# A change to a kernel

A Trainium2 kernel in raw Bass. Each change is traced through the code before it is run; then its result is given, and at the end why.

## The inputs

From the reference program:

~~~python
kernel_name = 'mk_seq_postln_d1_jaxref_r4_cb6094'
_drawn_inputs = setup_inputs
def setup_inputs(seed: int=0):
    np.random.seed(seed)
    _w = jnp.asarray
    def _L0_attn_setup():
        import jax, jax.numpy as jnp
        import numpy as np
        B, T, D = (4, 1024, 256)
        def _rmsnorm(y, w):
            return y * jax.lax.rsqrt(jnp.mean(y * y, axis=-1, keepdims=True) + 1e-06) * w
        key = jax.random.key(seed)
        ks = jax.random.split(key, 6)
        std = np.sqrt(2.0 / D).astype(np.float32)
        return {'x': jax.random.normal(ks[0], (B, T, D), dtype=jnp.float32), 'Wr': jax.random.normal(ks[1], (D, D), dtype=jnp.float32) * std, 'Wk': jax.random.normal(ks[2], (D, D), dtype=jnp.float32) * std, 'Wv': jax.random.normal(ks[3], (D, D), dtype=jnp.float32) * std, 'Wo': jax.random.normal(ks[4], (D, D), dtype=jnp.float32) * std, 'decay': jnp.ones((D,), dtype=jnp.float32) * 0.99, 'ln_w': jnp.ones((D,), dtype=jnp.float32)}
    _L0_attn_in = _L0_attn_setup()
    def _L0_ffn_setup():
        import jax, jax.numpy as jnp
        import numpy as np
        def _binarize(w):
            alpha = jax.lax.stop_gradient(jnp.mean(jnp.abs(w), axis=1, keepdims=True))
            bw = alpha * jnp.sign(w)
            return w + jax.lax.stop_gradient(bw - w)
        key = jax.random.key(seed)
        k1, k2, k3, k4, k5 = jax.random.split(key, 5)
        D, H = (256, 1024)
        x = jax.random.normal(k1, (64, 196, D), dtype=jnp.float32)
        w1 = jax.random.normal(k2, (H, D), dtype=jnp.float32) * 0.02
        b1 = jax.random.normal(k3, (H,), dtype=jnp.float32) * 0.02
        w2 = jax.random.normal(k4, (D, H), dtype=jnp.float32) * 0.02
        b2 = jax.random.normal(k5, (D,), dtype=jnp.float32) * 0.02
        return {'x': x, 'w1': w1, 'b1': b1, 'w2': w2, 'b2': b2}
    _L0_ffn_in = _L0_ffn_setup()
    _d = {'L0_attn_x': _L0_attn_in['x'], 'L0_attn_Wr': _L0_attn_in['Wr'], 'L0_attn_Wk': _L0_attn_in['Wk'], 'L0_attn_Wv': _L0_attn_in['Wv'], 'L0_attn_Wo': _L0_attn_in['Wo'], 'L0_attn_decay': _L0_attn_in['decay'], 'L0_attn_ln_w': _L0_attn_in['ln_w'], 'L0_ffn_w1': _L0_ffn_in['w1'], 'L0_ffn_b1': _L0_ffn_in['b1'], 'L0_ffn_w2': _L0_ffn_in['w2'], 'L0_ffn_b2': _L0_ffn_in['b2']}
    _x0 = _d['L0_attn_x']
    _d['L0_attn_x'] = jax.random.normal(jax.random.fold_in(jax.random.key(seed), 1), (8, 2048, 256), dtype=_x0.dtype)
    del _x0
    return _d
def setup_inputs(seed=0):
    import zlib
    import numpy as np
    out = dict(_drawn_inputs(seed))
    spreads = {'L0_attn_decay': (0.9900000095367432, 0.2), 'L0_attn_ln_w': (1.0, 0.2)}
    factors = {'L0_ffn_b1': 8.0, 'L0_ffn_b2': 2.923}
    for name, (base, spread) in spreads.items():
        noise = np.random.default_rng([zlib.crc32(name.encode()), seed]).standard_normal(out[name].shape)
        drawn = base * np.exp(spread * noise) if base else spread * noise
        out[name] = jnp.asarray(drawn.astype(out[name].dtype))
    for name, factor in factors.items():
        out[name] = (out[name] * factor).astype(out[name].dtype)
    return out
~~~

## The kernel

This version passes the check below. Parts that the changes do not touch are left out, as marked.

~~~python
import concourse.bass as bass
from concourse import mybir
from contextlib import ExitStack
P = 128
def postln_layer_kernel(nc, x, Wr, Wk, Wv, Wo, decay, ln_w, w1, b1, w2, b2, out):
    fp32, fp16, bf16 = mybir.dt.float32, mybir.dt.float16, mybir.dt.bfloat16
    ALU, ACT, AX = mybir.AluOpType, mybir.ActivationFunctionType, mybir.AxisListType
    B, T, D = x.shape
    H = w1.shape[0]
    CH = 512
    CPB = T // CH
    NCH = B * CPB
    TT = CH // P
    DC = D // P
    HC = H // P
# ... lines 16 to 27 left out
    with ctx:
        def sb(name, shape, dt=fp32):
            return ctx.enter_context(nc.sbuf_tensor(name, shape, dt))
        def sem(name):
            return ctx.enter_context(nc.semaphore(name))
# ... lines 33 to 46 left out
        alpha2_row = sb("alpha2_row", [P, TT // 2, D])
# ... lines 48 to 55 left out
        w1_in = sb("w1_in", [P, HC, D])
        w2_in = sb("w2_in", [P, DC, H])
        w1_sgn = sb("w1_sgn", [P, HC, D], fp16)
# ... lines 59 to 74 left out
        x_hi, x_lo = x_t[:, 0], x_t[:, 1]
# ... lines 76 to 89 left out
        ms = sb("ms", [P, TT])
# ... lines 91 to 100 left out
        x1_st = sb("x1_st", [P, 2, TT, D], fp16)
        x1_t = sb("x1_t", [P, 2, TT, DC, P], fp16)
        x1_hi, x1_lo = x1_t[:, 0], x1_t[:, 1]
        hid = sb("hid", [P, HC, CH])
# ... lines 105 to 110 left out
        z_neg = sb("z_neg", [P, TT])
        z_shift = sb("z_shift", [P, TT])
        warm = sb("warm", [P, 1])
        neg_one = sb("neg_one", [P, 1])
# ... lines 115 to 122 stand in the diff
        ps_s = ctx.enter_context(nc.psum_tensor("ps_s", [P, CH], fp32))
        f1_bank = [ps_f[:, 0, :], ps_f[:, 1, :], ps_r[:, 2, :]]
        NF = len(f1_bank)
        proj_bank = [ps_o[:, 0, :], ps_o[:, 1, :], ps_f[:, 0, :]]
# ... lines 127 to 133 stand in the diff
        ps_womax = ps_f[:, 0, 0:2]
        ps_arow = ps_s[:, CH - D:CH]
        w_max_16 = w_max[:, :].bitcast(bf16)[:, 1::2]
        s_proj_in = [sem(f"proj_in_s{n}") for n in range(3)]
        s_wo_in, s_w1_in, s_w2_in = (sem(n) for n in ("wo_in_s", "w1_in_s", "w2_in_s"))
        s_decay_in, s_lnw_in, s_b1_in, s_b2_in = (sem(n) for n in ("decay_in_s", "lnw_in_s", "b1_in_s", "b2_in_s"))
        s_zeroed, s_ident, s_const = sem("zeroed_s"), sem("ident_s"), sem("const_s")
        s_wmax, s_wsum = sem("wmax_s"), sem("wsum_s")
        s_setup_pe, s_setup_ev, s_setup_v, s_setup_a = (sem(n) for n in ("setup_pe", "setup_ev", "setup_v", "setup_a"))
        s_sgn, s_sgn2, s_ready = sem("sgn_s"), sem("sgn2_s"), sem("weights_ready_s")
        s_w1T, s_w2T = sem("w1T_s"), sem("w2T_s")
        s_winv, s_wscl, s_proj_hi, s_alpha = sem("winv_s"), sem("wscl_s"), sem("proj_hi_s"), sem("alpha_s")
        s_clip = sem("clip_s")
        s_lnw, s_wo_hi = sem("lnw_s"), sem("wo_hi_s")
        s_passed = [sem("passed_pool_s"), sem("passed_dve_s")]
        s_x_in = [sem(f"x_in_s{n}") for n in range(CPB)]
        s_xscl, s_xun = sem("xscl_s"), sem("xun_s")
        s_xtmp = sem("xtmp_s")
        s_tx, s_xh, s_xl, s_xt = sem("tx_s"), sem("xh_s"), sem("xl_s"), sem("xt_s")
        s_proj, s_r, s_kg, s_kvg = sem("proj_s"), sem("r_s"), sem("kg_s"), sem("kvg_s")
        s_scan, s_y, s_ysq, s_ysqs = sem("scan_s"), sem("y_s"), sem("ysq_s"), sem("ysqs_s")
        s_yq, s_yq2, s_yscl, s_yinv2, s_yh, s_yl = (sem(n) for n in (
            "yq_s", "yq2_s", "yscl_s", "yinv2_s", "yh_s", "yl_s"))
        s_bounds, s_xbounds = sem("bounds_s"), sem("xbounds_s")
        s_sums, s_root = sem("sums_s"), sem("root_s")
        s_o, s_ms, s_rms, s_u = sem("o_s"), sem("ms_s"), sem("rms_s"), sem("u_s")
        s_ust, s_umv, s_uve, s_urstd = sem("ust_s"), sem("umv_s"), sem("uve_s"), sem("urstd_s")
        s_x1, s_t1, s_x1h, s_x1l, s_x1t = sem("x1_s"), sem("t1_s"), sem("x1h_s"), sem("x1l_s"), sem("x1t_s")
        s_hh_odd = sem("hh_odd_s")
        s_issued = sem("issued_s")
        s_f1, s_gelu, s_hh, s_hl = sem("f1_s"), sem("gelu_s"), sem("hh_s"), sem("hl_s")
        s_f2, s_zmul, s_x1b, s_zadd = sem("f2_s"), sem("zmul_s"), sem("x1b_s"), sem("zadd_s")
        s_diag, s_arow = sem("diag_s"), sem("arow_s")
        s_hidden = sem("hidden_s")
        s_xsq, s_xroot = sem("xsq_s"), sem("xroot_s")
        s_zst, s_zmv, s_zve, s_zrstd, s_zout = sem("zst_s"), sem("zmv_s"), sem("zve_s"), sem("zrstd_s"), sem("zout_s")
        s_uneg, s_ushift = sem("uneg_s"), sem("ushift_s")
        s_zneg, s_zshift = sem("zneg_s"), sem("zshift_s")
        s_stored = [sem(f"stored_s{n}") for n in range(CPB)]
        def stand_alone(eng):
            eng.sem_inc(s_passed[eng is nc.vector], 1)
        def steps_of(eng, prologue, step):
            prologue()
            with eng.Fori(0, B - 1) as b:
                for j in range(CPB):
                    step(b * CPB + j, b, j, NCH)
            for j in range(CPB):
                step((B - 1) * CPB + j, B - 1, j, CPB - j)
# ... lines 182 to 185 left out
        def tile_groups(left):
            n = HC // 2 if left > 2 else 1
            return [slice(h, h + n) for h in range(0, HC, n)]
        POOL_TILES = [1, 3]
        ACT_TILES = [h for h in range(HC) if h not in POOL_TILES]
        pairs = [slice(h, h + 2) for h in range(0, HC, 2)]
        block = ctx.enter_context(nc.Block())
        @block.sync
        def _(sp):
# ... lines 195 to 207 left out
            sp.dma_start(w1_in[:, :, :], w1.rearrange("(c p) d -> p c d", p=P)).then_inc(s_w1_in, 16)
            sp.dma_start(w2_in[:, :, :], w2.rearrange("(c p) h -> p c h", p=P)).then_inc(s_w2_in, 16)
# ... lines 210 to 212 left out
            sp.dma_start(b2_row[:, :, :], b2.rearrange("(o n d) -> o n d", o=1, n=1).to_broadcast(
                [P, TT, D])).then_inc(s_b2_in, 16)
            load(3, 0, 3)
            sp.wait_ge(s_sgn, 1)
            sp.dma_start(w1T[:, :, :, :].rearrange("p hc dc t -> p (hc dc) t"),
                         w1_sgn[:, :, :].rearrange("p hc d -> p (hc d)"), transpose=True).then_inc(s_w1T, 16)
# ... lines 219 to 224 left out
            def step(i, b, j, left):
# ... lines 226 to 228 left out
                if left > 2:
# ... lines 230 to 232 left out
                    transpose(x1_t, x1_st).then_inc(s_x1t, 16)
# ... lines 234 to 243 left out
            for n in range(CPB):
                sp.wait_ge(s_stored[n], 16 + 16 * B + (16 if n == CPB - 1 else 0))
        @block.tensor
        def _(pe):
# ... lines 248 to 253 left out
            def TX(c, b, j, first=False, slot=0):
                if not first:
                    pe.wait_ge(s_kg, DC * c)
                    pe.wait_ge(s_kvg, DC * c)
                pe.wait_ge(s_x_in[j], 16 * b + 16)
                transposes(x_bank[slot][:, 0:DC, :], x_in[j], c).then_inc(s_tx, 1)
            def R(c, first, looped=True, ecs=range(DC), slot=0, ms=range(3)):
# ... lines 261 to 264 left out
                for ec in ecs:
                    for m in ms:
                        if m == 0 and (ec or slot):
                            pe.wait_ge(s_kg, DC * c + ec)
                        if m == 1 and (ec or slot):
                            pe.wait_ge(s_kvg, DC * c + ec)
                        if m == 2 and (ec or not first):
                            pe.wait_ge(s_r, DC * c + ec)
                        if m == 2 and not ec and looped:
                            pe.wait_ge(s_gelu, HC * c - 2 * HC + 6)
# ... lines 275 to 290 left out
            def O(c, k, last_chunk=False):
                dst = o_last if last_chunk else o_tok
                if k < 2:
                    pe.wait_ge(s_ysqs, c + 1)
# ... lines 295 to 320 left out
            def T1(c, j, first):
                pe.wait_ge(s_x1, TT * c + TT)
                if not first:
                    pe.wait_ge(s_gelu, HC * c)
                transposes(ps_f[:, :, :], res[j], c).then_inc(s_t1, 1)
            def F1(c, left, tiles=range(HC), moved=False, gates=2, sums_of=None):
# ... lines 327 to 330 left out
                for hc in tiles:
                    if hc == 0 and moved:
                        pe.wait_ge(s_gelu, HC * c)
                    if hc == NF - 1:
                        pe.wait_ge(s_r, DC * c + DC * min(left, gates))
                    if hc >= NF:
                        pe.wait_ge(s_gelu, HC * c + hc - NF + 1)
                    if sums_of is not None:
                        pe.wait_ge(s_ysqs, sums_of + 1)
                        pe.wait_ge(s_yq, sums_of + 1)
                        if left > 3:
                            pe.wait_ge(s_xtmp, sums_of + 3)
# ... lines 343 to 351 left out
            def sum_xbound(c):
                pe.wait_ge(s_xsq, c + 1)
                nc.tensor.matmul(ps_bounds[:, DC:DC + 1], ones_16[:, :], bounds_16[:, DC:DC + 1], start=True,
                                 stop=True).then_inc(s_xbounds, 1)
            def sum_bounds(c, left):
# ... lines 357 to 361 left out
                if left > 3:
                    pe.wait_ge(s_xtmp, c + 2)
                nc.tensor.matmul(ps_bounds[:, 0:n], ones_16[:, :], bounds_16[:, 0:n], start=True,
                                 stop=True).then_inc(s_bounds, 1)
            def sum_wmax(dst, m, n, maxima):
                pe.wait_ge(s_wmax, maxima)
                nc.tensor.matmul(dst, ones_16[:, :], w_max_16[:, m:m + n], start=True,
                                 stop=True).then_inc(s_wsum, 1)
            def F2(c, left, pieces):
# ... lines 371 to 375 left out
                for tiles, hcs in pieces:
                    for hc in hcs:
                        if tiles[0] == 0:
                            pe.wait_ge(s_hl, HC * c + hc + 1)
# ... lines 380 to 386 left out
            def F2_last(c):
                pe.wait_ge(s_zmul, 2 * c)
                for hc in range(HC):
                    pe.wait_ge(s_hl, HC * c + hc + 1)
# ... lines 391 to 416 left out
            def prologue():
# ... lines 418 to 420 left out
                for n in range(3):
                    proj_transposes(n)
                    if n == 0:
                        pe.wait_ge(s_xtmp, 1)
                        sum_wmax(ps_wmax[:, 0:1], 0, 1, 1)
                    if n == 1:
                        pe.wait_ge(s_wscl, 1)
                        sum_wmax(ps_wmax[:, 1:2], 1, 1, 2)
                for n in range(TT):
                    nc.tensor.transpose(ps_f[:, 1, 0:P], ident[:, :], ident[:, :])
                R(0, True, looped=False, ecs=(0,), ms=(0,))
                pe.wait_ge(s_wscl, 2)
                sum_wmax(ps_wmax[:, 2:3], 2, 1, 3)
                R(0, True, looped=False, ecs=(0,), ms=(1,))
                pe.wait_ge(s_wscl, 3)
                sum_xbound(1)
                R(0, True, looped=False, ecs=(0,), ms=(2,))
                wo_transposes()
# ... lines 439 to 469 stand in the diff
                if left > 2:
                    F2(i, left, [((0, 2), range(0, HC))] + odd)
                elif left > 1:
                    F2(i, left, [((0, 2), range(0, 2))])
                    T1(i + 1, (j + 1) % CPB, False)
# ... lines 475 to 477 left out
                if left > 1:
                    F1(i + 1, left - 1, range(0, 2), left > 2)
                if left > 2:
                    pe.wait_ge(s_ms, i + 2)
                    sum_bounds(i + 2, left)
                    F1(i + 1, left - 1, range(2, 3), True)
# ... lines 484 to 488 left out
                    if left > 3:
                        R(i + 3, False)
                elif left > 1:
                    F1(i + 1, left - 1, range(2, HC))
            steps_of(pe, prologue, step)
        @block.scalar
        def _(act):
            def xh(c, j, slot=0):
                act.wait_ge(s_tx, c + 1)
                act.wait_ge(s_xscl, c + 1)
                nc.scalar.activation(flat(x_split[slot][0]), banks(x_bank[slot][:, 0:DC, :]), ACT.Copy,
                                     scale=x_scl[:, j, 0:1]).then_inc(s_xh, 1)
            def r_gates(c, j, ecs=range(DC)):
                act.wait_ge(s_xun, c + 1)
                for ec in ecs:
# ... lines 504 to 515 stand in the diff
                act.wait_ge(s_xscl, c + 1)
                act.wait_ge(s_xt, 16 * c - 32)
                nc.scalar.activation(x_st[:, 0], x_in[j][:, :, :], ACT.Copy,
                                     scale=x_scl[:, j, 0:1]).then_inc(s_xh, 1)
            def x1h_rows(c, j):
                act.wait_ge(s_x1, TT * c + TT)
                act.wait_ge(s_x1t, 16 * c)
                nc.scalar.activation(x1_st[:, 0], res[j][:, :, :], ACT.Copy, scale=X1S).then_inc(s_x1h, 1)
            def x1h(c, nth):
                act.wait_ge(s_t1, nth)
                nc.scalar.activation(flat(x1_hi), banks(ps_f[:, :, :]), ACT.Copy, scale=X1S).then_inc(s_x1h, 1)
            def gelu(c, tiles=range(HC)):
                for hc in tiles:
                    act.wait_ge(s_f1, HC * c + hc + 1)
                    nc.scalar.activation(hid[:, hc, :], f1_bank[hc % NF], ACT.Gelu,
                                         bias=b1c[:, hc:hc + 1],
                                         scale=f1_scale[:, hc:hc + 1]).then_inc(s_gelu, 1)
# ... lines 533 to 539 stand in the diff
                nc.scalar.activation(x_sq[:, :, :], x_in[j][:, :, :], ACT.Square,
                                     accum_out=bounds[:, DC:DC + 1]).then_inc(s_xsq, 1)
            def norm1(c, b, j):
                act.wait_ge(s_ushift, c)
                act.wait_ge(s_stored[j], 16 * b + 16)
                for tt in range(TT):
                    nc.scalar.activation(res[j][:, tt, :], u[:, tt, :], ACT.Identity, bias=u_shift[:, tt:tt + 1],
                                         scale=u_rstd[:, tt:tt + 1]).then_inc(s_x1, 1)
# ... lines 548 to 558 left out
            def hh(c, part):
                act.wait_ge(s_gelu, HC * c + part.stop)
                nc.scalar.activation(hid_hi[:, part, :], hid[:, part, :], ACT.Copy,
                                     scale=hid_scale[:, :]).then_inc(s_hh, part.stop - part.start)
# ... lines 563 to 569 left out
            act.wait_ge(s_setup_v, 1)
# ... lines 571 to 577 left out
            def clip_table(n):
                cols = slice(n * CH, (n + 1) * CH)
                for dc in range(DC):
                    nc.scalar.activation(clip_g[:, dc, cols], steps[:, cols], ACT.Exp, bias=log_clip[:, :],
                                         scale=dec_c[:, 2, dc:dc + 1]).then_inc(s_setup_a, 1)
            def wo_split_hi():
                act.wait_ge(s_setup_pe, 4)
                act.wait_ge(s_lnw, 1)
                for dc in range(DC):
                    nc.scalar.activation(wo_hi[:, dc, :], ps_f[:, 1, dc * D:(dc + 1) * D], ACT.Copy,
                                         scale=lnw_scl[:, dc:dc + 1]).then_inc(s_wo_hi, 1)
            def signs(src, dst, landed, done_s):
                act.wait_ge(landed, 16)
                nc.scalar.activation(dst[:, :, :], src[:, :, :], ACT.Sign).then_inc(done_s, 1)
# ... lines 592 to 603 stand in the diff
                for n in range(TT // 2):
                    nc.scalar.activation(alpha2_row[:, n, :], ps_arow, ACT.Copy)
            def prologue():
                proj_split_hi(0)
                proj_split_hi(1)
                act.wait_ge(s_setup_a, 2)
                act.wait_ge(s_const, 1)
                clip_table(0)
# ... lines 612 to 646 stand in the diff
                norm1(i + 1, b + (j + 1) // CPB, (j + 1) % CPB)
                x1h_rows(i + 1, (j + 1) % CPB)
                r_gates(i + 2, (j + 2) % CPB, (1,))
                if left > 3:
                    xh_rows(i + 3, (j + 3) % CPB)
            def step(i, b, j, left):
                if left == 2:
                    x1h(i + 1, 2)
                if left > 2:
                    ysq(i + 2, (0,))
                    if left > 4:
                        xsq(i + 4, b + 1, j, looped=True)
                    ysq(i + 2, (1,))
# ... lines 660 to 683 left out
        def _(dve):
            def xl(c, j, slot=0):
                dve.wait_ge(s_xh, c + 1)
                nc.vector.scalar_tensor_tensor(out=flat(x_split[slot][1]), in0=banks(x_bank[slot][:, 0:DC, :]),
                                               scalar=x_scl[:, j, 0:1], in1=flat(x_split[slot][0]), op0=ALU.mult,
                                               op1=ALU.subtract).then_inc(s_xl, 1)
            def take_xbound(c, j):
                dve.wait_ge(s_xbounds, c + 1)
                nc.vector.tensor_scalar(x_scl[:, j, 1:2], ps_bounds[:, DC:DC + 1], TINY, 1.0 / TOP ** 2, ALU.max,
                                        ALU.mult).then_inc(s_xtmp, 1)
            def take_bounds(c, xj=None):
                dve.wait_ge(s_bounds, c + 1)
                nc.vector.tensor_reduce(y_q[:, 0:1], ps_bounds[:, 0:DC], AX.X, ALU.add).then_inc(s_yq, 1)
                if xj is not None:
                    nc.vector.tensor_scalar(x_scl[:, xj, 1:2], ps_bounds[:, DC:DC + 1], TINY, 1.0 / TOP ** 2, ALU.max,
                                            ALU.mult).then_inc(s_xtmp, 1)
# ... lines 700 to 702 left out
            def kvs(c, j, ec, between=None):
                dve.wait_ge(s_xun, c + 1)
                dve.wait_ge(s_proj, 6 * c + 3 * ec + 1)
                nc.vector.scalar_tensor_tensor(out=k_sb[:, ec, :], in0=ps_r[:, 0, :], scalar=x_scl[:, j, 2:3],
                                               in1=clip_g[:, ec, j * CH:(j + 1) * CH], op0=ALU.mult,
                                               op1=ALU.mult).then_inc(s_kg, 1)
                if between is not None:
                    between()
                dve.wait_ge(s_proj, 6 * c + 3 * ec + 2)
                dve.wait_ge(s_kg, DC * c + ec + 1)
# ... lines 713 to 719 stand in the diff
                nc.vector.tensor_tensor_scan(state[j % 2][:, ec, :], decay_f[:, ec, :], kvg[:, ec, :], first,
                                             ALU.mult, ALU.add).then_inc(s_scan, 1)
                dve.wait_ge(s_scan, 2 * c + ec + 1)
# ... lines 723 to 729 stand in the diff
                                               op1=ALU.subtract).then_inc(s_yl, 1)
            def mean_sq(c):
                dve.wait_ge(s_sums, c + 1)
                nc.vector.tensor_scalar(ms[:, :], ps_s[:, 0:TT], 1.0 / D, 4.0 * EPS_RMS, ALU.mult,
                                        ALU.add).then_inc(s_ms, 1)
            def residual1(c, j, src=o_tok, first=False):
                dve.wait_ge(s_rms, c + 1)
                if not first:
# ... lines 738 to 744 left out
            def ustats(c):
                for tt in range(TT):
                    dve.wait_ge(s_u, TT * c + tt + 1)
                    nc.vector.bn_stats(u_st[:, tt, :], u[:, tt, :]).then_inc(s_ust, 1)
                dve.wait_ge(s_ust, TT * c + TT)
                stand_alone(dve)
                for tt in range(TT):
                    nc.vector.bn_aggr(u_mv[:, tt, :], u_st[:, tt, :]).then_inc(s_umv, 1)
            def norm1(c, b, j):
                dve.wait_ge(s_urstd, c + 1)
                dve.wait_ge(s_stored[j], 16 * b + 16)
                for tt in range(TT):
                    nc.vector.tensor_scalar(res[j][:, tt, :], u[:, tt, :], u_mv[:, tt, 0:1], u_rstd[:, tt:tt + 1],
                                            ALU.subtract, ALU.mult).then_inc(s_x1, 1)
# ... lines 759 to 762 left out
            def x1l_rows(c, j):
                dve.wait_ge(s_x1h, c + 1)
                nc.vector.scalar_tensor_tensor(out=x1_st[:, 1], in0=res[j][:, :, :], scalar=X1S,
                                               in1=x1_st[:, 0], op0=ALU.mult, op1=ALU.subtract).then_inc(s_x1l, 1)
            def x1l(c):
                dve.wait_ge(s_x1h, c + 1)
# ... lines 769 to 781 stand in the diff
            def zmul(c, halves):
                for half in halves:
                    dve.wait_ge(s_f2, 2 * c + half + 1)
                    nc.vector.tensor_tensor(z_t[:, 2 * half:2 * half + 2, :], o_tok[:, 2 * half:2 * half + 2, :],
                                            alpha2_row[:, :, :], ALU.mult).then_inc(s_zmul, 1)
# ... lines 787 to 790 left out
            def diagonal():
                dve.wait_ge(s_hidden, 1)
# ... lines 793 to 795 left out
            def z_last(c, j):
                dve.wait_ge(s_x1b, 16 * c + 16)
                dve.wait_ge(s_zneg, c)
                for tt in range(TT):
                    dve.wait_ge(s_f2, 2 * c + tt + 1)
                    nc.vector.tensor_tensor(z_t[:, tt, :], z_bank[tt], alpha2_row[:, 0, :], ALU.mult).then_inc(s_zmul, 1)
# ... lines 802 to 818 left out
            chain = sem("dve_setup_chain")
# ... lines 820 to 840 left out
            nc.vector.tensor_scalar_max(dec_c[:, 1, :], dec_c[:, 1, :], CLIP_DEC).then_inc(s_setup_v, 1)
# ... lines 842 to 853 left out
            def wo_maxima():
                dve.wait_ge(s_wo_in, 16)
                dve.wait_ge(s_lnw_in, 16)
                nc.vector.tensor_reduce(w_max[:, 3:4], wo_in[:, :, :], AX.XY, ALU.max,
                                        apply_absolute_value=True).then_inc(s_wmax, 1)
                nc.vector.tensor_reduce(w_max[:, 4:5], lnw_c[:, :], AX.X, ALU.max,
                                        apply_absolute_value=True).then_inc(s_wmax, 1)
            def wo_scale():
                dve.wait_ge(s_wsum, 4)
                link(nc.vector.tensor_scalar_max(w_max[:, 3:5], ps_womax, TINY_ROOT))
                link(nc.vector.tensor_scalar(w_max[:, 3:4], w_max[:, 3:4], w_max[:, 4:5], 1.0 / TOP, ALU.mult,
                                             ALU.mult))
                nc.vector.tensor_copy(wo_inv[:, :], w_max[:, 3:4])
                link(nc.vector.reciprocal(w_scl[:, 3:4], w_max[:, 3:4]))
                nc.vector.tensor_scalar(lnw_scl[:, :], lnw_c[:, :], w_scl[:, 3:4], None, ALU.mult).then_inc(s_lnw, 1)
            def wo_split_lo():
                dve.wait_ge(s_wo_hi, DC)
                for dc in range(DC):
                    last = nc.vector.scalar_tensor_tensor(out=wo_lo[:, dc, :], in0=ps_f[:, 1, dc * D:(dc + 1) * D],
                                                          scalar=lnw_scl[:, dc:dc + 1], in1=wo_hi[:, dc, :],
                                                          op0=ALU.mult, op1=ALU.subtract)
                last.then_inc(s_setup_v, 1)
            def hidden_bound():
                dve.wait_ge(s_alpha, HC)
                dve.wait_ge(s_b1_in, 16)
                link(nc.vector.scalar_tensor_tensor(out=hid_bound[:, 0, :], in0=b1c[:, :], scalar=-1.0,
                                                    in1=b1c[:, :], op0=ALU.mult, op1=ALU.max))
                link(nc.vector.tensor_tensor(hid_bound[:, 1, :], hid_bound[:, 0, :], alpha1[:, :], ALU.add))
                nc.vector.tensor_reduce(w_max[:, 5:6], hid_bound[:, 1, :], AX.X, ALU.max).then_inc(s_wmax, 1)
# ... lines 883 to 958 stand in the diff
                    zmul(i, (0,))
                if left > 2:
                    take_bounds(i + 2, j if left > 4 else None)
# ... lines 962 to 964 left out
                if left > 2:
                    yl(i + 2)
# ... lines 967 to 978 left out
        def _(pool):
            def scales(c, j):
                pool.wait_ge(s_xtmp, c + 1)
                nc.gpsimd.tensor_tensor(x_scl[:, j, 0:1], x_scl[:, j, 1:2], neg_half[:, 0:1], ALU.pow).then_inc(s_xscl, 1)
            def unscales(c, j):
                pool.wait_ge(s_xscl, c + 1)
                nc.gpsimd.tensor_tensor(x_root[:, :], x_scl[:, j, 0:1], x_scl[:, j, 1:2], ALU.mult).then_inc(s_xroot, 1)
                pool.wait_ge(s_xroot, c + 1)
                nc.gpsimd.tensor_tensor(x_scl[:, j, 2:5], w_inv[:, :],
                                        x_root[:, :].to_broadcast([P, 3]), ALU.mult).then_inc(s_xun, 1)
# ... lines 989 to 1000 left out
            def ysqs(c):
                pool.wait_ge(s_ysq, 2 * c + 2)
                nc.gpsimd.tensor_tensor(y_sqs[:, :], y_sq[:, 0, :], y_sq[:, 1, :], ALU.add).then_inc(s_ysqs, 1)
            def root_rms(c):
                pool.wait_ge(s_ms, c + 1)
                nc.gpsimd.tensor_tensor(root[:, :], ms[:, :], neg_half[:, :], ALU.pow).then_inc(s_root, 1)
# ... lines 1007 to 1010 left out
            def root_u(c, shifted=False):
# ... lines 1012 to 1021 left out
            def hh_odd(c, part):
                pool.wait_ge(s_gelu, HC * c + part.stop)
                nc.gpsimd.tensor_scalar(hid_hi[:, part, :], hid[:, part, :], hid_scale[:, :], 1.0, ALU.mult,
                                        ALU.mult).then_inc(s_hh_odd, 1)
# ... lines 1026 to 1066 left out
            pool.wait_ge(s_setup_v, 1)
# ... lines 1068 to 1070 left out
            scales(0, 0)
            pool.wait_ge(s_winv, 1)
            unscales(0, 0)
            def clip_min(n):
                for dc in range(DC):
                    pool.wait_ge(s_setup_a, 3 + DC * n + dc)
                    nc.gpsimd.tensor_scalar(clip_g[:, dc, n * CH:(n + 1) * CH], clip_g[:, dc, n * CH:(n + 1) * CH],
                                            1.0, 1.0, ALU.min, ALU.mult).then_inc(s_clip, 1)
            def prologue():
                clip_min(0)
                scales(1, 1)
                unscales(1, 1)
# ... lines 1083 to 1105 stand in the diff
                if left > 2:
                    ysqs(i + 2)
                    y_scale(i + 2)
                    y_unscale(i + 2)
                if left > 2:
                    root_rms(i + 2)
                if left in (2, 3):
                    for h in POOL_TILES:
                        hh_odd(i + 1, slice(h, h + 1))
                if left > 4:
                    scales(i + 4, j)
                    unscales(i + 4, j)
                if left > 1:
                    root_z(i)
# ... lines 1120 to 1125 stand in the diff
_OUTS = [((8, 2048, 256), 'float32')]
def kernel(**inputs):
    import numpy as _np
    import concourse.bacc as _bacc
# ... lines 1130 to 1144 left out
~~~

## The check

Each version is built for the chip and then run in the instruction-level simulator with its race detector on. The run must end, and the outputs must be finite and agree with the reference within bounds. A version can fail by a data race, a semaphore race, a deadlock, NaN or inf, wrong values, a read of memory that it has not written, or a refusal by the build. The simulator fills memory that was never written with NaN and refuses most reads of bytes that still belong to an earlier tile.

## Change 1, to the kernel above

~~~diff
--- before.py
+++ after.py
@@ -115,8 +115,8 @@
         neg_half = sb("neg_half", [P, TT])
         halves = sb("halves", [P, 2])
         z_t = w1_in[:, 0:TT, :]
-        abs_w1 = hid[:, 0:HC // 2, :].rearrange("p a (b d) -> p (a b) d", d=D)
-        abs_w2 = hid[:, HC // 2:HC, :].rearrange("p (c a) t -> p c (a t)", c=DC)
+        y_second = x1_st[:, :, :, :].rearrange("p s tt d -> p (s tt d)").bitcast(fp32).rearrange(
+            "p (c t) -> p c t", c=DC)
         ps_o = ctx.enter_context(nc.psum_tensor("ps_o", [P, 2, CH], fp32))
         ps_f = ctx.enter_context(nc.psum_tensor("ps_f", [P, 2, CH], fp32))
         ps_r = ctx.enter_context(nc.psum_tensor("ps_r", [P, 3, CH], fp32))
@@ -127,7 +127,7 @@
         o_tok = ps_o[:, :, :].rearrange("p a (b d) -> p (a b) d", d=D)
         z_bank = [t[:, n, 0:D] for t in (ps_o, ps_r) for n in range(2)]
         o_last = ps_r[:, 0:2, :].rearrange("p a (b d) -> p (a b) d", d=D)
-        x_bank, x_split = [ps_r, ps_o], [(x_hi, x_lo), (x1_hi, x1_lo)]
+        x_bank, x_split = [ps_r, ps_o, ps_f], [(x_hi, x_lo), (x1_hi, x1_lo), (x_hi, x_lo)]
         ps_bounds = ps_s[:, TT:TT + DC + 1]
         bounds_16 = bounds[:, :].bitcast(bf16)[:, 1::2]
         ps_wmax = ps_s[:, TT + DC + 1:TT + DC + 7]
@@ -439,31 +439,25 @@
                 sum_wmax(ps_womax, 3, 2, 5)
                 TX(1, 0, 1, True, slot=1)
                 R(0, True, looped=False, ecs=(1,))
-                R(1, False, looped=False, ecs=(0,), slot=1)
-                pe.wait_ge(s_xtmp, 2)
-                sum_bounds(0, 0)
+                R(1, False, looped=False, ecs=(0,), slot=1, ms=range(2))
+                sum_bounds(0, NCH)
+                R(1, False, looped=False, ecs=(0,), slot=1, ms=(2,))
+                pe.wait_ge(s_setup_v, 2)
+                TX(2, 0, 2, True, slot=2)
                 R(1, False, looped=False, ecs=(1,), slot=1)
                 O(0, 0)
+                R(2, False, looped=False, ecs=(0,), slot=2, ms=range(2))
                 pe.wait_ge(s_ms, 1)
-                sum_xbound(2)
-                TX(2, 0, 2)
-                pe.wait_ge(s_xtmp, 3)
-                sum_bounds(1, 0)
-                R(2, False, looped=False, ecs=(0,), ms=range(2))
+                sum_bounds(1, NCH)
+                R(2, False, looped=False, ecs=(0,), slot=2, ms=(2,))
+                R(2, False, looped=False, ecs=(1,), slot=2)
                 T1(0, 0, True)
+                sum_wmax(ps_wmax[:, 5:6], 5, 1, 6)
                 O(1, 1)
-                pe.wait_ge(s_ms, 2)
-                sum_wmax(ps_wmax[:, 5:6], 5, 1, 6)
                 pe.wait_ge(s_w1T, 16)
-                F1(0, NCH, range(NF))
-                pe.wait_ge(s_ready, 2)
-                sum_xbound(3)
-                F1(0, NCH, range(NF, HC))
+                F1(0, NCH, gates=3)
                 pe.wait_ge(s_xtmp, 4)
                 alpha2_to_row()
-                pe.wait_ge(s_gelu, 6)
-                R(2, False, looped=False, ecs=(0,), ms=(2,))
-                R(2, False, looped=False, ecs=(1,))
                 pe.wait_ge(s_w2T, 16)
             def step(i, b, j, left):
                 odd = [((1,), range(0, HC)), ((3,), range(0, HC))]
@@ -504,12 +498,12 @@
                     act.wait_ge(s_proj, 6 * c + 3 * ec + 3)
                     nc.scalar.activation(r_tanh[:, ec, :], ps_r[:, 2, :], ACT.Tanh,
                                          scale=x_scl[:, j, 4:5]).then_inc(s_r, 1)
-            def ysq(c, ecs=range(DC)):
+            def ysq(c, ecs=range(DC), y=y):
                 for ec in ecs:
                     act.wait_ge(s_y, 2 * c + ec + 1)
                     nc.scalar.activation(y_sq[:, ec, :], y[:, ec, :], ACT.Square,
                                          accum_out=bounds[:, ec:ec + 1]).then_inc(s_ysq, 1)
-            def yh(c):
+            def yh(c, y=y):
                 act.wait_ge(s_yscl, c + 1)
                 nc.scalar.activation(y_hi[:, :, :], y[:, :, :], ACT.Copy, scale=y_scl[:, :]).then_inc(s_yh, 1)
             def xh_rows(c, j):
@@ -533,7 +527,7 @@
             def xsq(c, b, j, first=False, looped=False):
                 act.wait_ge(s_x_in[j], 16 * b + 16)
                 if looped:
-                    act.wait_ge(s_xbounds, CPB)
+                    act.wait_ge(s_xbounds, 2)
                     act.wait_ge(s_bounds, c - 2)
                 elif not first:
                     act.wait_ge(s_xbounds, c)
@@ -592,12 +586,12 @@
             def alphas1():
                 act.wait_ge(s_w1_in, 16)
                 for hc in range(HC):
-                    nc.scalar.activation(abs_w1[:, hc, :], w1_in[:, hc, :], ACT.Abs,
+                    nc.scalar.activation(w1_in[:, hc, :], w1_in[:, hc, :], ACT.Abs,
                                          accum_out=alpha1[:, hc:hc + 1]).then_inc(s_alpha, 1)
             def alphas2():
                 act.wait_ge(s_w2_in, 16)
                 for dc in range(DC):
-                    nc.scalar.activation(abs_w2[:, dc, :], w2_in[:, dc, :], ACT.Abs,
+                    nc.scalar.activation(w2_in[:, dc, :], w2_in[:, dc, :], ACT.Abs,
                                          accum_out=alpha2[:, dc:dc + 1]).then_inc(s_alpha, 1)
             def take_alpha2_row():
                 act.wait_ge(s_arow, 1)
@@ -612,35 +606,42 @@
                 proj_split_hi(2)
                 xsq(1, 0, 1)
                 r_gates(0, 0, (0,))
+                xh(1, 1, slot=1)
                 wo_split_hi()
-                xh(1, 1, slot=1)
-                signs(w1_in, w1_sgn, s_w1_in, s_sgn)
+                clip_table(1)
                 r_gates(0, 0, (1,))
-                clip_table(1)
-                ysq(0)
+                ysq(0, (0,))
+                xsq(2, 0, 2)
+                ysq(0, (1,))
                 r_gates(1, 1, (0,))
                 yh(0)
+                xh(2, 2, slot=2)
+                signs(w1_in, w1_sgn, s_w1_in, s_sgn)
+                clip_table(2)
+                r_gates(1, 1, (1,))
                 signs(w2_in, w2_sgn, s_w2_in, s_sgn2)
-                r_gates(1, 1, (1,))
-                xsq(2, 0, 2)
+                act.wait_ge(s_ysqs, 1)
+                ysq(1, y=y_second)
+                xsq(3, 0, 3, looped=True)
                 alphas1()
-                act.wait_ge(s_ysqs, 1)
-                ysq(1)
-                xh(2, 2)
-                yh(1)
-                clip_table(2)
+                r_gates(2, 2, (0,))
+                yh(1, y_second)
+                alphas2()
                 x1h(0, 1)
-                alphas2()
-                xsq(3, 0, 3)
+                clip_table(3)
+                r_gates(2, 2, (1,))
                 nc.scalar.activation(warm[:, :], ones_col[:, :], ACT.Gelu)
                 act.wait_ge(s_ready, 1)
-                gelu(0, range(0, HC - 2))
+                gelu(0, range(0, 2))
                 act.wait_ge(s_ready, 2)
-                hh(0, tile_groups(NCH)[0])
-                gelu(0, range(HC - 2, HC))
+                hh(0, pairs[0])
+                gelu(0, range(2, 4))
+                gelu(0, range(4, 6))
+                hh(0, pairs[2])
+                gelu(0, range(6, 8))
+                x1h_rows(1, 1)
+                xh_rows(3, 3)
                 take_alpha2_row()
-                clip_table(3)
-                second_part(0, 0, 0, NCH)
             def second_part(i, b, j, left):
                 hh(i, tile_groups(left)[1])
                 r_gates(i + 2, (j + 2) % CPB, (0,))
@@ -713,7 +714,7 @@
                 nc.vector.scalar_tensor_tensor(out=kvg[:, ec, :], in0=ps_r[:, 1, :], scalar=x_scl[:, j, 3:4],
                                                in1=k_sb[:, ec, :], op0=ALU.mult,
                                                op1=ALU.mult).then_inc(s_kvg, 1)
-            def scans(c, j, ec):
+            def scans(c, j, ec, y=y):
                 dve.wait_ge(s_kvg, DC * c + ec + 1)
                 dve.wait_ge(s_r, DC * c + ec + 1)
                 first = state[(j + 1) % 2][:, ec, CH - 1:CH] if j % CPB else 0.0
@@ -723,7 +724,7 @@
                 nc.vector.scalar_tensor_tensor(out=y[:, ec, :], in0=r_tanh[:, ec, :], scalar=1.0,
                                                in1=state[j % 2][:, ec, :], op0=ALU.add,
                                                op1=ALU.mult).then_inc(s_y, 1)
-            def yl(c):
+            def yl(c, y=y):
                 dve.wait_ge(s_yh, c + 1)
                 nc.vector.scalar_tensor_tensor(out=y_lo[:, :, :], in0=y[:, :, :], scalar=y_scl[:, :],
                                                in1=y_hi[:, :, :], op0=ALU.mult,
@@ -769,13 +770,17 @@
                 nc.vector.scalar_tensor_tensor(out=flat(x1_lo), in0=banks(ps_f[:, :, :]), scalar=X1S,
                                                in1=flat(x1_hi), op0=ALU.mult,
                                                op1=ALU.subtract).then_inc(s_x1l, 1)
-            def hl(c, part, tail=None):
-                if tail is None:
-                    dve.wait_ge(s_hh, HC * c + (HC // 2 if part.stop <= HC // 2 else HC))
+            def hl(c, part, tail=None, first=False):
+                if first and pairs.index(part) % 2:
+                    dve.wait_ge(s_hh_odd, pairs.index(part) // 2 + 1)
+                elif first:
+                    dve.wait_ge(s_hh, part.start // 2 + 2)
+                elif tail is None:
+                    dve.wait_ge(s_hh, HC * c - HC // 2 + (HC // 2 if part.stop <= HC // 2 else HC))
                 elif part.start in POOL_TILES:
-                    dve.wait_ge(s_hh_odd, len(POOL_TILES) * tail + POOL_TILES.index(part.start) + 1)
+                    dve.wait_ge(s_hh_odd, 2 + len(POOL_TILES) * tail + POOL_TILES.index(part.start) + 1)
                 else:
-                    dve.wait_ge(s_hh, HC * (NCH - 2) + len(ACT_TILES) * tail + ACT_TILES.index(part.start) + 1)
+                    dve.wait_ge(s_hh, HC * (NCH - 2) - HC // 2 + len(ACT_TILES) * tail + ACT_TILES.index(part.start) + 1)
                 nc.vector.scalar_tensor_tensor(out=hid_lo[:, part, :], in0=hid[:, part, :], scalar=hid_scale[:, :],
                                                in1=hid_hi[:, part, :], op0=ALU.mult,
                                                op1=ALU.subtract).then_inc(s_hl, part.stop - part.start)
@@ -883,76 +888,79 @@
                 nc.vector.tensor_scalar_mul(f1_scale[:, :], alpha1[:, :], 1.0 / (D * X1S)).then_inc(s_ready, 1)
             def hidden_scale():
                 dve.wait_ge(s_wsum, 5)
-                dve.wait_ge(s_alpha, HC + DC)
                 link(nc.vector.tensor_scalar_max(w_max[:, 5:6], ps_wmax[:, 5:6], TINY))
                 link(nc.vector.reciprocal(w_scl[:, 5:6], w_max[:, 5:6]))
                 nc.vector.tensor_scalar_mul(hid_scale[:, :], w_scl[:, 5:6], HTOP).then_inc(s_ready, 1)
+                dve.wait_ge(s_alpha, HC + DC)
                 nc.vector.tensor_scalar(alpha2[:, :], alpha2[:, :], w_max[:, 5:6], 1.0 / (H * HTOP), ALU.mult,
                                         ALU.mult).then_inc(s_hidden, 1)
             def prologue():
+                wo_maxima()
                 take_xbound(1, 1)
                 dve.wait_ge(s_clip, 1)
                 kvs(0, 0, 0)
-                wo_maxima()
                 scans(0, 0, 0)
+                wo_scale()
                 dve.wait_ge(s_clip, 2)
                 kvs(0, 0, 1)
-                wo_scale()
                 xl(1, 1, slot=1)
+                wo_split_lo()
                 scans(0, 0, 1)
-                wo_split_lo()
+                take_bounds(0, 2)
                 dve.wait_ge(s_clip, 2 * DC)
                 kvs(1, 1, 0)
-                take_bounds(0)
+                scans(1, 1, 0, y_second)
                 yl(0)
-                scans(1, 1, 0)
+                xl(2, 2, slot=2)
                 kvs(1, 1, 1)
                 mean_sq(0)
-                scans(1, 1, 1)
-                take_xbound(2, 2)
+                scans(1, 1, 1, y_second)
                 residual1(0, 0, first=True)
                 ustats(0)
-                take_bounds(1)
-                xl(2, 2)
+                dve.wait_ge(s_clip, 3 * DC)
+                kvs(2, 2, 0)
+                take_bounds(1, 3)
                 norm1(0, 0, 0)
-                yl(1)
+                yl(1, y_second)
+                hidden_bound()
                 x1l(0)
                 mean_sq(1)
-                dve.wait_ge(s_clip, 3 * DC)
-                kvs(2, 2, 0)
-                hidden_bound()
+                scans(2, 2, 0)
+                hidden_scale()
                 residual1(1, 1)
-                hidden_scale()
+                ustats(1)
                 diagonal()
-                ustats(1)
-                take_xbound(3, 3)
-                hl(0, pairs[0])
+                hl(0, pairs[0], first=True)
+                norm1(1, 0, 1)
+                hl(0, pairs[1], first=True)
+                hl(0, pairs[2], first=True)
+                x1l_rows(1, 1)
+                hl(0, pairs[3], first=True)
+                kvs(2, 2, 1)
+                scans(2, 2, 1)
             def first_part(i, b, j, left):
                 parts = tile_groups(left)
                 residual1(i + 1, (j + 1) % CPB, o_tok if left > 2 else o_last)
                 if left > 2:
                     ustats(i + 1)
                     kvs(i + 2, (j + 2) % CPB, 0, between=lambda: hl(i, pairs[0]))
-                else:
-                    for part in parts[:2]:
-                        hl(i, part, 0)
-                    ustats(i + 1)
-                    norm1(i + 1, b + (j + 1) // CPB, (j + 1) % CPB)
-            def step(i, b, j, left):
-                parts = tile_groups(left)
-                if left > 2:
                     for part in pairs[1:]:
                         hl(i, part)
                     x1l_rows(i + 1, (j + 1) % CPB)
                     scans(i + 2, (j + 2) % CPB, 0)
                     kvs(i + 2, (j + 2) % CPB, 1)
                     scans(i + 2, (j + 2) % CPB, 1)
-                elif left > 1:
+                else:
+                    for part in parts[:2]:
+                        hl(i, part, 0)
+                    ustats(i + 1)
+                    norm1(i + 1, b + (j + 1) // CPB, (j + 1) % CPB)
                     for part in parts[2:5]:
                         hl(i, part, 0)
                     x1l(i + 1)
                     for part in parts[5:]:
                         hl(i, part, 0)
+            def step(i, b, j, left):
                 if left > 3:
                     xl_rows(i + 3, (j + 3) % CPB)
                 if left > 1:
@@ -1083,23 +1091,26 @@
                 clip_min(1)
                 y_scale(0)
                 y_unscale(0)
+                scales(2, 2)
                 ysqs(0)
+                unscales(2, 2)
                 root_rms(0)
-                scales(2, 2)
-                unscales(2, 2)
+                clip_min(2)
                 root_u(0)
                 y_scale(1)
                 y_unscale(1)
                 ysqs(1)
-                clip_min(2)
+                scales(3, 3)
                 root_rms(1)
-                scales(3, 3)
                 unscales(3, 3)
                 clip_min(3)
+                pool.wait_ge(s_ready, 2)
+                root_u(1, True)
+                hh_odd(0, pairs[1])
+                hh_odd(0, pairs[3])
                 pool.wait_ge(s_b2_in, 16)
             def step(i, b, j, left):
                 if left > 1:
-                    root_u(i + 1, left > 2)
                     x1b(i, j)
                 if left == 2:
                     x1b(i + 1, (j + 1) % CPB)
@@ -1120,6 +1131,8 @@
                 else:
                     for half in range(2):
                         root_z_half(i, half)
+                if left > 2:
+                    root_u(i + 2, left > 3)
             steps_of(pool, prologue, step)
 _INS = ['L0_attn_x', 'L0_attn_Wr', 'L0_attn_Wk', 'L0_attn_Wv', 'L0_attn_Wo', 'L0_attn_decay', 'L0_attn_ln_w',
         'L0_ffn_w1', 'L0_ffn_b1', 'L0_ffn_w2', 'L0_ffn_b2']
~~~

### Trace

1. The diff in order.
   - Names: `abs_w1`/`abs_w2` (views of `hid`) go. `y_second` is `x1_st` seen as fp32. `x_bank` gains `ps_f`, with split `(x_hi, x_lo)`.
   - PE prologue: chunk 2 goes through `ps_f`. `sum_xbound(2)` and `sum_xbound(3)` become `sum_bounds(0, NCH)` and `sum_bounds(1, NCH)`. `F1(0, NCH, gates=3)` runs whole.
   - ACT: `y=` parameters, looped `xsq` waits `s_xbounds` 2, Abs works in place, and the prologue is rewritten without `second_part(0, ...)`.
   - DVE: `scans` and `yl` take `y`, `hl` is renumbered, `s_alpha` wait moves, chunk 1's `norm1` is on DVE, and the head of the body of `step` moves into `first_part`.
   - Pool: clip and scale order, `root_u(1, True)`, `hh_odd` for two pairs, and `root_u(i + 2, left > 3)` at the step's end.

2. `y_second` size: 2*4*256 fp16 is 4096 B, or 1024 fp32, as [P, 2, 512], the shape that `y[:, ec, :]` of width CH needs. `scans(1, 1, ec, y_second)` writes it before `ysq(1, y=y_second)`, which waits `s_y` 3 and 4. `yh(1, y_second)` and `yl(1, y_second)` follow. Who overwrites `x1_st` next? `x1h_rows(1, 1)` waits `s_x1` 8, raised by DVE `norm1(1, 0, 1)`, which follows `yl(1, y_second)` on DVE and depends on O(1). It also waits `s_x1t` 16. The old `second_part(0, ...)` had that same wait before chunk 1's transpose, so the 16 comes from an omitted line.

3. Abs in place: `signs(w1_in, ...)` and `signs(w2_in, ...)` both precede `alphas1`/`alphas2` on ACT. `z_t` is a view of `w1_in`; DVE writes it only after `hidden_bound` has seen `s_alpha` 8. Other aliases of `w2_in`, if any, are in omitted lines.

4. `ps_f` for chunk 2: could `TX(2, 0, 2, True, slot=2)` overwrite Wo's transposes? `pe.wait_ge(s_setup_v, 2)` needs the increment after `wo_split_lo`, itself behind `s_wo_hi` 2. The printed increments are 1 at dec_c and 1 there; omitted setup lines could hold more, which is not assumed. `x_hi` is rewritten by `xh(2, 2, slot=2)` at `s_tx` 3. TX(2) follows all of R(0) on PE, and the Trainium skill's TensorE page says matmuls complete in program order. `T1(0, 0, True)` rewrites `ps_f` after R(2), which consumes `xh` and `xl`.

5. Bounds counters. `s_xbounds` ends at 2, matching `take_xbound(1, 1)` and looped `xsq`. `sum_bounds(0, NCH)` waits `s_xtmp` 2, and `take_bounds(0, 2)` makes it 3. `sum_bounds(1, NCH)` waits 3, and `take_bounds(1, 3)` makes it 4. Step 0 waits 4. `xsq(3, looped)` waits `s_bounds` 1, so the column of chunk 2 has been summed; `xsq(4)` waits 2. `ysq(1)` overwrites bounds columns 0 and 1 only after `yh(0)`, whose scale came from `s_bounds` 1.

6. Bank `ps_s`, PE writes against DVE reads. `take_bounds(0, 2)` has a second read after `s_yq`. Sums of O(0) come after R(1, ec 1), which waits `s_kg` 3 from `kvs(1, 1, 0)`, later on DVE. `sum_bounds(1)` waits `s_ms` 1. `sum_wmax(..., 6)` follows T1(0), behind `norm1(0)`, after `take_bounds(1, 3)`. `hidden_scale` runs after `mean_sq(1)`, so O(1)'s sums have already landed. The next write is `alpha2_to_row`, whose matmul operand comes from `diagonal()`, after `hidden_scale`; its wait is omitted. A later start flag clears bits, not the data of column 12, by the skill's PSUM page.

7. Deadlock walk. PE TX(1) lets ACT `xh(1)` go. DVE `wo_scale` needs `s_wsum` 4, which PE reaches after `wo_maxima`, now first on DVE. ACT `wo_split_hi` then allows `wo_split_lo`. `scans(0,0,1)` needs `s_r` 2, from R(0, ec 1). `ysq(0)` and `xsq(2)` feed `sum_bounds(0)`. PE stops at R(1, ec 1) for `s_kg` 3; DVE needs `s_clip` 4, and Pool gets `s_setup_a` 6 from `clip_table(1)`. `xl(2)` needs TX(2), already issued before that R. `mean_sq(0)` needs the sums of O(0), which wait for `s_ysqs` 1.

8. Continued: `kvs(2, 2, 0)` needs `s_clip` 6 and `s_proj` 13. Pool gets `s_setup_a` 8 from `clip_table(2)`, placed before `r_gates(1, 1, (1,))`; R(2, ec 0) needs `s_kg` and `s_kvg` 4, both given by `kvs(1, 1, 1)`. R(2, ec 1) needs `s_kg` 5 and `s_r` 5, the latter after `alphas1`. T1(0) needs `norm1(0)`, whose Pool `root_u(0)` follows `clip_min(2)`. `yh(1)` precedes `x1h(0, 1)`, so `yl(1)`, `hidden_bound` and `s_wmax` 6 are reachable before `x1l(0)`. `F1(0)` at hc 2 waits `s_r` 6, done before any gelu.

9. `hl` counters. ACT raises `s_hh` to 2 and 4; pair 0 waits 2, pair 2 waits 4/2+2 = 4. Pool raises `s_hh_odd` to 1 and 2; pairs 1 and 3 wait 1 and 2. Chunk 1 waits 8-4+4 = 8 and 12, equal to 4+4 and 4+8. Tail base is 4+8*(NCH-3) = 8*(NCH-2)-4, with odd base 2. All match. Pool reads `hid_scale` after `s_ready` 2.

10. Removed ordering: chunk 1 no longer passes through ACT `norm1` and `s_ushift`. Can `ustats(2)` overwrite `u_mv` while Pool computes the shift of chunk 1? `residual1(2)` waits `s_rms` 3, issued by Pool after `root_u(1, True)`. ACT's first looped `norm1` waits `s_ushift` 2, met by `root_u(2, True)`. The shift of the index by one turns `left > 2` into `left > 3`, so the same chunks are covered through the tail.

11. `r_tanh` and `y_sq`. `r_gates(2, 2, ...)` comes after `ysq(1)` waited `s_y` 4, so chunk 1's reads are over. `scans(2, 2, 0)` rewrites `y` after `yl(0)`. ACT `ysq(2, (0,))` waits `s_y` 5, behind `mean_sq(1)`, so Pool has read `y_sq`. `ps_r[:, 0:2]` keeps R(2, ec 1) until `kvs(2, 2, 1)`; R(3) follows `sum_bounds(2)`, whose bounds come from the chunk 2 scans. Its `s_ysq` wait is in omitted lines.

12. DVE `first_part` absorbs the head of the next step. The call is omitted; if it closes `step`, the instruction order is unchanged in loop and tail. The prologue supplies `kvs(2, 2, 1)` and its scan in place of step 0's head.

13. No printed line yields a fault. The riskiest new access is TX(2) into `ps_f`, closed by `pe.wait_ge(s_setup_v, 2)`. Next is `y_second` in `x1_st`, closed by `act.wait_ge(s_x1, TT * c + TT)`. Residual risk is in omitted aliases and waits. The forecast is a pass.

Verdict before the run: it passes the check (chance of passing: 75 in 100).

### Result

The version failed with a data race.

~~~text
RaceCondition: Single-core race (core 0)
READ(alpha2_row) without proper synchronization with prior op WRITE(alpha2_row) which is Activation instruction #63, but this READ is only synchronized with Activation instructions through #62.
Prior Instruction I-2319 : ACT Activation wait:S[arow_s]>=1 out=[dt.float32@alpha2_row_set:[[512, 128], [1, 256]]] in=[dt.float32@ps_s_set+256:[[512, 128], [1, 256]], 0, 1, 0] func=ActivationFunctionType.Copy 
Current Instruction I-3146 : DVE TensorTensor wait:S[f2_s]>=R[DVE_tmp_3143] out=[dt.float32@w1_in_set:[[2048, 128], [1, 512]]] in=[dt.float32@ps_o_set:[[1024, 128], [1, 512]], dt.float32@alpha2_row_set:[[512, 128], [1, 512]]] op=AluOpType.mult  update:S[zmul_s]++1
~~~

## Trying a fix

The message pairs an ACT write of `alpha2_row`, Activation #63, which waits `s_arow` 1, with the DVE TensorTensor of `zmul`, which waits only `s_f2`. DVE is synchronised with ACT through #62. The write is the first Copy in `take_alpha2_row`; neither Copy increments a semaphore. Before the change `second_part(0, 0, 0, NCH)` followed it, and `hh` there raised `s_hh`, for which DVE waits before it reads the row. Change 1 moved that `hh` work earlier and left `take_alpha2_row()` last in the ACT prologue, behind `xh_rows(3, 3)`, which is likely #62. A repair can put both copies before an ACT increment that DVE waits for ahead of `zmul(0, ...)`. Placing them before `x1h_rows(1, 1)` does so: DVE `x1l_rows(1, 1)` waits `s_x1h` 2. Waiting later on `s_xh` would rest on a left-out body. `z_last` comes later and is covered too.

~~~diff
--- before.py
+++ after.py
@@ -640,7 +640,7 @@
                 hh(0, pairs[2])
                 gelu(0, range(6, 8))
+                take_alpha2_row()
                 x1h_rows(1, 1)
                 xh_rows(3, 3)
-                take_alpha2_row()
             def second_part(i, b, j, left):
                 hh(i, tile_groups(left)[1])
~~~

DVE's wait for `s_x1h` 2 then covers both row copies. The new risk is a cycle: ACT waits `s_arow` before it releases `x1l_rows(1, 1)`. PE reaches `alpha2_to_row` after F1(0), whose gelu waits are met, and `s_xtmp` 4; DVE issues `diagonal()` before any `hl` and before `x1l_rows`. No printed wait closes a cycle. No count changes. A second race hidden by the first one remains possible, as do left-out waits. Chance of passing: 82 in 100.

The patched version passed the check.

The run confirms that copies placed before `x1h_rows(1, 1)` are ordered ahead of DVE's reads, and that ACT's earlier wait for `s_arow` closes no cycle; the patched version was not run on a chip. It cures the fault and keeps the change. `x1h_rows(1, 1)` and `xh_rows(3, 3)` now start only after the row. Placing the copies between those two calls would hold back only `xh_rows(3, 3)`, but needs a wait in the left-out `xl_rows`. Of the `hh` work in `second_part(0, 0, 0, NCH)`, only tiles 4 and 5 moved earlier on ACT; tiles 6 and 7 went to Pool, in `hh_odd(0, pairs[3])`.

## Why change 1 failed

An unsignalled compute write is covered for a reader on another engine by a later increment on a compute instruction or a drain of its own engine that the reader waits for, directly or through other engines' waits. In the passing kernel `hl(0, pairs[2])` waited for `s_hh` 8, raised after the copies. The Trainium skill's overview page says engines run in parallel and synchronize only through semaphores, so the missing edge is real on a chip. Before `zmul`, DVE also needs `s_f2` 1, so wrong data there depends on timing (not run).

The trace in hindsight. No step visited `take_alpha2_row()` or `alpha2_row`. Step 1 noted that the ACT prologue lost `second_part(0, ...)`, but no later step listed all the orderings that left with it. Step 2 used that call only for its `s_x1t` wait. Step 9 recounted the new `s_hh` values without asking what the old wait had also covered. Step 12 compared DVE's instruction order, not what its waits covered on ACT.

The printed text showed it: `nc.scalar.activation(alpha2_row[:, n, :], ps_arow, ACT.Copy)` has no `then_inc`, no ACT call follows it in the new prologue, and `zmul` waits only for `s_f2`. Step 13's "No printed line yields a fault" was therefore false, as was its placing of the residual risk in omitted lines. It named two accesses as the riskiest, and the message concerns neither. The counts in steps 5 and 9 hold on recount.

To carry over. When a prologue is reordered or a call removed, find each write on that engine that raises no semaphore, and name the later increment and the reader's wait, or the chain of waits through other engines, that cover it before and after the change.
